# A change to a kernel

A Trainium2 kernel in raw Bass. Each change is traced through the code before it is run; then its result is given, and at the end why.

## The kernel

This version passes the check below. Parts that the changes do not touch are left out, as marked.

~~~python
from contextlib import ExitStack
import concourse.bass as bass
from concourse import mybir
P = 128
F32 = mybir.dt.float32
F32R = mybir.dt.float32r
BF16 = mybir.dt.bfloat16
U32 = mybir.dt.uint32
I32 = mybir.dt.int32
ALU = mybir.AluOpType
ACT = mybir.ActivationFunctionType
AX_X = mybir.AxisListType.X
ds = bass.ds
LN_EPS = 1e-5
BETA_EPS = 1e-6
ALPHA_LOG_SCALE = -8.0
BIG = 3.0e38
GROUP = 4
class Chain:
    def __init__(self, eng, sem):
        self.eng, self.sem, self.n, self.base = eng, sem, 0, None
    def link(self, ins):
        ins.then_inc(self.sem, 1)
        self.n += 1
        self.eng.wait_ge(self.sem, self.n if self.base is None else self.base + self.n)
    def repeat(self, i, first, per_turn):
        self.base = (i - first) * per_turn
        self.mark = self.n
    def end_turn(self, turns, per_turn):
        assert self.n - self.mark == per_turn, (self.n - self.mark, per_turn)
        self.base = None
        self.n = self.mark + turns * per_turn
def normalise_and_route(nc, sb, t, x, router_w, w1, w2, xn_dram):
    N, D = x.shape
    E, _, H = w1.shape
    NT = N // P
    NG = NT // GROUP
    KD, KH = D // P, H // P
    GC = GROUP * P
    T = t["tiles"]
    WD = KD * H
    x_v = x.rearrange("(g q p) d -> g p q d", q=GROUP, p=P)
    xn_v = xn_dram.rearrange("(g q p) d -> g p q d", q=GROUP, p=P)
    w1_v = w1.rearrange("e (k p) h -> e p k h", p=P)
    w2_v = w2.rearrange("e (k p) d -> e p k d", p=P)
    with ExitStack() as ctx:
        def sem(name):
            return ctx.enter_context(nc.semaphore(name))
        def tile(name, shape, dt=F32):
            return ctx.enter_context(nc.sbuf_tensor(name, shape, dt))
        xa = tile("xa", [P, 2, GROUP, D])
        xn = tile("xn", [P, 2, GROUP, D])
        xT = tile("xT", [P, 2, KD, GC])
        stage1 = tile("stage1", [P, WD])
        stage2 = tile("stage2", [P, WD])
        bn6 = tile("bn6", [P, 2, GROUP, 6])
        mv = tile("mv", [P, 2, GROUP, 2])
        std = tile("std", [P, 2, GROUP])
        sv = tile("sv", [P, 2, GROUP])
# ... lines 60 to 115 left out
        xT_ps = ctx.enter_context(nc.psum_tensor("xT_ps", [P, 2, KD, GC], F32))
        lg_ps = ctx.enter_context(nc.psum_tensor("lg_ps", [P, 2, GC], F32))
        pf_ps = ctx.enter_context(nc.psum_tensor("pf_ps", [P, 2, NT * E], F32))
        ident = t["ident"]
        block = ctx.enter_context(nc.Block())
        TURNS = NG // 2
        @block.sync
        def _(sp):
            def group_of(view, g):
                return view[g] if isinstance(g, int) else view[ds(g, 1)].rearrange("o p q d -> (o p) q d")
            def expert_in(i):
                for src, dst, landed in ((w1_v, stage1, w1_in), (w2_v, stage2, w2_in)):
                    if not (isinstance(i, int) and i == 0):
                        sp.wait_ge(w_lo, 2 * i)
                    s = group_of(src, i)
                    sp.dma_start(dst[:].rearrange("p (k n) -> p k n", k=s.shape[1]), s).then_inc(landed, 16)
            def turn(i, last):
                for j in range(2):
                    g = 2 * i + j
                    sp.wait_ge(xn_ready, g + 1)
                    sp.dma_start(group_of(xn_v, g), xn[:, j]).then_inc(xn_stored[j], 16)
                    if not last:
                        sp.dma_start(xa[:, j], group_of(x_v, g + 2)).then_inc(x_in[j], 16)
# ... lines 139 to 151 left out
        def _(pool):
# ... lines 153 to 163 left out
            def split_low(i, first):
                for n, (stage, landed) in enumerate(((stage1, w1_in), (stage2, w2_in))):
                    pool.wait_ge(w_hi, 2 * i + n + 1)
                    at = ds(i * 2 * WD + n * WD, WD)
                    pool.tensor_tensor(t["w_lo"][:, at], stage[:], t["w_hi"][:, at].bitcast(F32),
                                       ALU.subtract).then_inc(w_lo, 1)
            with pool.Fori(0, E) as i:
                split_low(i, False)
        @block.scalar
        def _(act):
            def deviations(g, j, first):
                act.wait_ge(stats_ready, g + 1)
                if not first:
                    act.wait_ge(xn_ready, g - 1)
                act.activation(std[:, j], mv[:, j, :, 1], ACT.Sqrt, bias=eps[:])
                act.activation(sv[:, j], mv[:, j, :, 1], ACT.Sqrt).then_inc(std_ready, 1)
            def turn(i, first, last):
                for j in range(2):
                    g = 2 * i + j
                    if not (last and j == 1):
                        deviations(g + 1, 1 - j, first and j == 0)
                    act.wait_ge(xT_psum, g + 1)
                    if not first:
                        act.wait_ge(lg_psum, g - 1)
                    for k in range(KD):
                        ev = act.activation(xT[:, j, k], xT_ps[:, j, k], ACT.Copy)
                    ev.then_inc(xT_ready, 1)
                    stage, landed = ((stage1, w1_in), (stage2, w2_in))[j]
                    act.wait_ge(landed, 16 * (i + 1))
                    act.activation(t["w_hi"][:, ds(i * 2 * WD + j * WD, WD)], stage[:], ACT.Copy).then_inc(w_hi, 1)
            act.wait_ge(pool_const, 1)
            deviations(0, 0, True)
# ... lines 196 to 202 left out
        def _(pe):
            pe.wait_ge(small_in, 16)
            pe.wait_ge(dve_const, 1)
            for k in range(KD):
                tr = pe.transpose(pf_ps[:, 0, k * E:(k + 1) * E], rrow[:, k * P:(k + 1) * P], ident[0:E, 0:E])
            tr.then_inc(rT_psum, 1)
            def transposes(g, j, first):
                pe.wait_ge(xn_ready, g + 1)
                if not first:
                    pe.wait_ge(xT_ready, g - 1)
                for k in range(KD):
                    for q in range(GROUP):
                        tr = pe.transpose(xT_ps[:, j, k, q * P:(q + 1) * P], xn[:, j, q, k * P:(k + 1) * P], ident[:])
                tr.then_inc(xT_psum, 1)
            def logits(g, j, copied):
                pe.wait_ge(xT_ready, g + 1)
                if copied is not None:
                    pe.wait_ge(logits_copied, copied)
                for q in range(GROUP):
                    for k in range(KD):
                        mm = pe.matmul(lg_ps[:, j, q * E:(q + 1) * E], xT[:, j, k, q * P:(q + 1) * P], rT[:, k],
                                       start=(k == 0), stop=(k == KD - 1))
                mm.then_inc(lg_psum, 1)
            def turn(i, first):
                transposes(2 * i, 0, False)
                logits(2 * i - 1, 1, None if first else 2 * i - 2)
                transposes(2 * i + 1, 1, False)
                logits(2 * i, 0, 2 * i - 1)
# ... lines 231 to 242 left out
            def place(i, j, n, flags):
                pe.wait_ge(onehot_ready, 2 * i + j + 1)
                for c in range(2):
                    mm = pe.matmul(perm, ohb[:, j, c], oha[:, j, c].rearrange("p v a -> p (v a)"),
                                   start=flags[0] and c == 0, stop=flags[1] and c == 1)
                mm.then_inc(onehot_used, 1)
            place(0, 0, 0, (True, False))
# ... lines 250 to 256 left out
        def _(dve):
            ch = Chain(dve, dve_chain)
            dve.wait_ge(pool_const, 1)
            dve.tensor_scalar(ident[:], row_f[:], col_f[:], None, ALU.is_equal).then_inc(dve_const, 1)
            dve.tensor_scalar(tri[:], row_f[:], col_f[:], None, ALU.is_gt)
            def stats(g, i, j):
                dve.wait_ge(x_in[j], 16 * (i + 1))
                for q in range(GROUP):
                    ins = dve.bn_stats(bn6[:, j, q], xa[:, j, q])
                ch.link(ins)
                dve.memset(spare[:], 0.0)
                for q in range(GROUP):
                    ins = dve.bn_aggr(mv[:, j, q], bn6[:, j, q])
                ins.then_inc(stats_ready, 1)
            def finish(g, i, j, first):
                dve.wait_ge(std_ready, g + 1)
                dve.reciprocal(rstd[:, j], std[:, j])
                ch.link(dve.reciprocal(isv[:, j], sv[:, j]))
                dve.tensor_tensor(t["r1"][:, ds(g * GROUP, GROUP)], std[:, j], isv[:, j], ALU.mult)
                if not first:
                    dve.wait_ge(xn_stored[j], 16 * i)
                    dve.wait_ge(xT_psum, g - 1)
                for q in range(GROUP):
                    ins = dve.tensor_scalar(xn[:, j, q], xa[:, j, q], mv[:, j, q, 0:1], rstd[:, j, q:q + 1],
                                            ALU.subtract, ALU.mult)
                ins.then_inc(xn_ready, 1)
            def keep_logits(g, j):
                dve.wait_ge(lg_psum, g + 1)
                dve.tensor_copy(logit[:, ds(g * GROUP, GROUP)],
                                lg_ps[:, j, 0:GROUP * E].rearrange("p (q e) -> p q e", q=GROUP)).then_inc(logits_copied, 1)
# ... lines 287 to 291 left out
            def turn(i, first):
                stats(2 * i + 2, i + 1, 0)
                finish(2 * i + 1, i, 1, first)
                if not first:
                    keep_logits(2 * i - 1, 1)
                stats(2 * i + 3, i + 1, 1)
                finish(2 * i + 2, i + 1, 0, False)
                keep_logits(2 * i, 0)
# ... lines 300 to 311 left out
            def spread_e(ap):
                return ap.unsqueeze(2).to_broadcast([P, NT, E])
            def spread_t(ap):
                return ap.unsqueeze(1).to_broadcast([P, NT, E])
            score = logit
            for n in range(2):
                ch.link(dve.tensor_reduce(best[n][:], score[:], AX_X, ALU.max))
                ch.link(dve.tensor_tensor(wk[0][:], score[:], spread_e(best[n][:]), ALU.is_equal))
                ch.link(dve.scalar_tensor_tensor(wk[1][:], wk[0][:], float(E), spread_t(iota_e[:]), ALU.mult, ALU.subtract))
                ch.link(dve.tensor_reduce(ix[:], wk[1][:], AX_X, ALU.max))
                ch.link(dve.tensor_tensor(wk[2][:], wk[1][:], spread_e(ix[:]), ALU.is_equal))
# ... lines 323 to 327 left out
            dve.tensor_tensor(chosen[:], oh[0][:], oh[1][:], ALU.add).then_inc(chosen_ready, 1)
            dve.tensor_tensor(ix[:], best[1][:], best[0][:], ALU.subtract).then_inc(score_gap, 1)
            dve.wait_ge(prefix_psum, 1)
            ch.link(dve.tensor_copy(tot[:], pf_ps[:, 1].rearrange("p (t e) -> p e t", e=E)))
# ... lines 332 to 339 left out
            ch.link(dve.tensor_tensor_scan(end_e[:], tiles_e[:], zeros_nt[:, 0:E], 0.0, ALU.add, ALU.add))
            ch.link(dve.tensor_tensor(start_e[:], end_e[:], tiles_e[:], ALU.subtract))
            ch.link(dve.tensor_tensor(inc[:], inc[:], tot[:], ALU.subtract))
            ch.link(dve.scalar_tensor_tensor(tot[:], start_e[:].unsqueeze(2).to_broadcast([P, E, NT]), float(P),
                                             inc[:], ALU.mult, ALU.add))
# ... lines 345 to 350 left out
            dve.tensor_scalar(a_i[:], t["slots"][:].bitcast(I32), 7, None, ALU.logical_shift_right)
            ch.link(dve.tensor_scalar(b_i[:], t["slots"][:].bitcast(I32), P - 1, None, ALU.bitwise_and))
            dve.tensor_copy(a_f[:], a_i[:])
            ch.link(dve.tensor_copy(b_f[:], b_i[:]))
            def onehots(i, j, first):
                tt = 2 * i + j
                if not first:
                    dve.wait_ge(onehot_used, tt - 1)
                for c in range(2):
                    dve.tensor_scalar(ohb[:, j, c], iota_b[:], b_f[:, c, ds(tt, 1)], None, ALU.is_equal)
                    dve.tensor_scalar(oha[:, j, c, 0], iota_ab[:], a_f[:, c, ds(tt, 1)], col_f[:], ALU.is_equal, ALU.mult)
                    ins = dve.tensor_scalar(oha[:, j, c, 1], iota_ab[:], a_f[:, c, ds(tt, 1)], iota_t[:, ds(tt, 1)],
                                            ALU.is_equal, ALU.mult)
                ins.then_inc(onehot_ready, 1)
            onehots(0, 0, True)
            onehots(0, 1, True)
            with dve.Fori(1, NT // 2) as i:
                onehots(i, 0, False)
                onehots(i, 1, False)
            dve.wait_ge(gap_exp, 1)
            ch.link(dve.tensor_scalar(den[:], dexp[:], 1.0, None, ALU.add))
            ch.link(dve.reciprocal(t["wts"][:, 0], den[:]))
            dve.tensor_tensor(t["wts"][:, 1], t["wts"][:, 0], dexp[:], ALU.mult)
            ch.link(dve.tensor_tensor(cmp_e[:], end_e[0:1].unsqueeze(1).to_broadcast([1, T, E]),
                                      iota_a[0:1].unsqueeze(2).to_broadcast([1, T, E]), ALU.is_le))
            ch.link(dve.tensor_reduce(texp_f[:], cmp_e[:], AX_X, ALU.add))
            dve.tensor_scalar(t["tile_expert"][:], texp_f[:], float(E - 1), float(2 * WD), ALU.min, ALU.mult)
            dve.wait_ge(onehot_used, NT)
            ch.link(dve.tensor_copy(tokf[:], lg_ps[:, 0, T:2 * T]))
            dve.scalar_tensor_tensor(t["token_of_slot"][:], tokf[:], float(P), lg_ps[:, 0, 0:T],
                                     ALU.mult, ALU.add).then_inc(routed, 1)
            dve.wait_ge(routed, 1)
def experts(nc, t, xn_dram, y_dram, raw_loads):
    T = t["tiles"]
    D = xn_dram.shape[1]
    KD = D // P
    H = t["H"]
    KH = H // P
    WD = KD * H
    E = t["E"]
    RING = 4
    with ExitStack() as ctx:
        def sem(name):
            return ctx.enter_context(nc.semaphore(name))
        def tile(name, shape, dt=F32):
            return ctx.enter_context(nc.sbuf_tensor(name, shape, dt))
        idx = [tile(f"idx{n}", [P, 1], U32) for n in range(RING)]
        xg = [tile(f"xg{n}", [P, D]) for n in range(RING)]
        x_hi = tile("x_hi", [P, 2, D], F32R)
        x_lo = tile("x_lo", [P, 2, D], F32R)
        relu = tile("relu", [P, 2, H])
        h2 = tile("h2", [P, 2, H])
        h_hi = tile("h_hi", [P, 2, H], F32R)
        h_lo = tile("h_lo", [P, 2, H], F32R)
        y_sb = tile("y_sb", [P, RING, D])
        spare = tile("spare_2", [1, RING])
        minus_half = tile("minus_half_2", [1, 1])
        x_ps = ctx.enter_context(nc.psum_tensor("x_ps", [P, 2, 512], F32))
        h_ps = ctx.enter_context(nc.psum_tensor("h_ps", [P, 2, 512], F32))
        hT_ps = ctx.enter_context(nc.psum_tensor("hT_ps", [P, 2, 512], F32))
        y_ps = ctx.enter_context(nc.psum_tensor("y_ps", [P, 2, 512], F32))
        raw_in = t["raw_in"]
        idx_ready = sem("idx_ready")
        gathered = [sem(f"gathered{n}") for n in range(RING)]
        x_turned, h_done, h_turned, y_done = sem("x_turned"), sem("h_done"), sem("h_turned"), sem("y_done")
        x_hi_ready, relu_ready, h_hi_ready = sem("x_hi_ready"), sem("relu_ready"), sem("h_hi_ready")
        x_lo_ready, h2_ready, h_lo_ready, y_copied = sem("x_lo_ready"), sem("h2_ready"), sem("h_lo_ready"), sem("y_copied")
        y_stored = [sem(f"y_stored{n}") for n in range(RING)]
        ident, w_hi, w_lo = t["ident"], t["w_hi"], t["w_lo"]
        block = ctx.enter_context(nc.Block())
        TURNS = T // RING
        assert T % RING == 0
        @block.gpsimd
        def _(pool):
            def pick(a, n, i):
                if not (isinstance(i, int) and i == 0):
                    pool.wait_ge(gathered[n], 16 * i)
                pool.tensor_copy(idx[n][:], t["token_of_slot"][:, ds(a, 1)]).then_inc(idx_ready, 1)
            def gather(a, n, i):
                if not (isinstance(i, int) and i == 0):
                    pool.wait_ge(x_turned, a - RING + 1)
                pool.wait_ge(idx_ready, a + 1)
                pool.tensor_tensor(spare[:, n:n + 1], minus_half[:], minus_half[:], ALU.add)
                pool.indirect_dma_start(xg[n][:], None, xn_dram,
                                        bass.IndirectOffsetOnAxis(ap=idx[n][:], axis=0)).then_inc(gathered[n], 16)
            pool.memset(minus_half[:], -0.5)
            pick(0, 0, 0)
            for n in range(RING):
                pick(n + 1, (n + 1) % RING, (n + 1) // RING)
                gather(n, n, 0)
            with pool.Fori(1, TURNS - 1) as i:
                for n in range(RING):
                    pick(RING * i + n + 1, (n + 1) % RING, i + (n + 1) // RING)
                    gather(RING * i + n, n, i)
            for n in range(RING):
                if n + 1 < RING:
                    pick(T - RING + n + 1, n + 1, TURNS - 1)
                gather(T - RING + n, n, TURNS - 1)
        @block.tensor
        def _(pe):
            def turn_x(a, n, i):
                pe.wait_ge(gathered[n % RING], 16 * (i + n // RING + 1))
                if not (isinstance(a, int) and a < 2):
                    pe.wait_ge(x_lo_ready, a - 1)
                for k in range(KD):
                    tr = pe.transpose(x_ps[:, n % 2, k * P:(k + 1) * P], xg[n % RING][:, k * P:(k + 1) * P], ident[:])
                tr.then_inc(x_turned, 1)
            def weights_of(a, count):
                _, starts = nc.values_load_multi_w_load_instructions(
                    t["tile_expert"][0:1, ds(a, count)], engines=[mybir.EngineType.PE],
                    min_val=0, max_val=(E - 1) * 2 * WD,
                    skip_runtime_bounds_check_because="block 1 caps the expert at E - 1")
                return starts
            def first_product(a, n, start):
                pe.wait_ge(x_lo_ready, a + 1)
                if not (isinstance(a, int) and a < 2):
                    pe.wait_ge(h2_ready, a - 1)
                for k in range(KD):
                    at = ds(start + k * H, H)
                    xs = slice(k * P, (k + 1) * P)
                    out = h_ps[:, n % 2, 0:H]
                    pe.matmul(out, x_hi[:, n % 2, xs], w_hi[:, at], start=(k == 0), stop=False)
                    pe.matmul(out, x_hi[:, n % 2, xs], w_lo[:, at], start=False, stop=False)
                    mm = pe.matmul(out, x_lo[:, n % 2, xs], w_hi[:, at], start=False, stop=(k == KD - 1))
                mm.then_inc(h_done, 1)
            def turn_h(a, n):
                pe.wait_ge(h2_ready, a + 1)
                if not (isinstance(a, int) and a < 2):
                    pe.wait_ge(h_lo_ready, a - 1)
                for k in range(KH):
                    tr = pe.transpose(hT_ps[:, n % 2, k * P:(k + 1) * P], h2[:, n % 2, k * P:(k + 1) * P], ident[:])
                tr.then_inc(h_turned, 1)
            def second_product(a, n, start):
                pe.wait_ge(h_lo_ready, a + 1)
                if not (isinstance(a, int) and a < 2):
                    pe.wait_ge(y_copied, a - 1)
                for k in range(KH):
                    at = ds(start + WD + k * D, D)
                    hs = slice(k * P, (k + 1) * P)
                    out = y_ps[:, n % 2, 0:D]
                    pe.matmul(out, h_hi[:, n % 2, hs], w_hi[:, at], start=(k == 0), stop=False)
                    pe.matmul(out, h_hi[:, n % 2, hs], w_lo[:, at], start=False, stop=False)
                    mm = pe.matmul(out, h_lo[:, n % 2, hs], w_hi[:, at], start=False, stop=(k == KH - 1))
                mm.then_inc(y_done, 1)
            def step(a, n, i, starts):
                last = isinstance(a, int) and a + 1 >= T
                if not (isinstance(a, int) and a + 2 >= T):
                    turn_x(a + 2, n + 2, i)
                turn_h(a, n)
                if not last:
                    first_product(a + 1, n + 1, starts[n + 1])
                second_product(a, n, starts[n])
            turn_x(0, 0, 0)
            turn_x(1, 1, 0)
            starts = weights_of(0, RING + 1)
            first_product(0, 0, starts[0])
            for n in range(RING):
                step(n, n, 0, starts)
            with pe.Fori(1, TURNS - 1) as i:
                starts = weights_of(RING * i, RING + 1)
                for n in range(RING):
                    step(RING * i + n, n, i, starts)
            starts = weights_of(T - RING, RING)
            for n in range(RING):
                step(T - RING + n, n, TURNS - 1, starts)
        @block.scalar
        def _(act):
            def high_x(a, n):
                act.wait_ge(x_turned, a + 1)
                if not (isinstance(a, int) and a < 2):
                    act.wait_ge(h_done, a - 1)
                act.activation(x_hi[:, n % 2], x_ps[:, n % 2, 0:D], ACT.Copy).then_inc(x_hi_ready, 1)
            def relu_h(a, n):
                act.wait_ge(h_done, a + 1)
                if not (isinstance(a, int) and a < 2):
                    act.wait_ge(h2_ready, a - 1)
                act.activation(relu[:, n % 2], h_ps[:, n % 2, 0:H], ACT.Relu).then_inc(relu_ready, 1)
            def high_h(a, n):
                act.wait_ge(h_turned, a + 1)
                if not (isinstance(a, int) and a < 2):
                    act.wait_ge(y_done, a - 1)
                act.activation(h_hi[:, n % 2], hT_ps[:, n % 2, 0:H], ACT.Copy).then_inc(h_hi_ready, 1)
            def step(a, n):
                if not (isinstance(a, int) and a + 2 >= T):
                    high_x(a + 2, n + 2)
                high_h(a, n)
                if not (isinstance(a, int) and a + 1 >= T):
                    relu_h(a + 1, n + 1)
            high_x(0, 0)
            high_x(1, 1)
            relu_h(0, 0)
            for n in range(RING):
                step(n, n)
            with act.Fori(1, TURNS - 1) as i:
                for n in range(RING):
                    step(RING * i + n, n)
            for n in range(RING):
                step(T - RING + n, n)
        @block.vector
        def _(dve):
            def low_x(a, n):
                dve.wait_ge(x_hi_ready, a + 1)
                if not (isinstance(a, int) and a < 2):
                    dve.wait_ge(h_done, a - 1)
                dve.tensor_tensor(x_lo[:, n % 2], x_ps[:, n % 2, 0:D], x_hi[:, n % 2].bitcast(F32),
                                  ALU.subtract).then_inc(x_lo_ready, 1)
            def square(a, n):
                dve.wait_ge(relu_ready, a + 1)
                if not (isinstance(a, int) and a < 2):
                    dve.wait_ge(h_turned, a - 1)
                dve.tensor_tensor(h2[:, n % 2], h_ps[:, n % 2, 0:H], relu[:, n % 2], ALU.mult).then_inc(h2_ready, 1)
            def low_h(a, n):
                dve.wait_ge(h_hi_ready, a + 1)
                if not (isinstance(a, int) and a < 2):
                    dve.wait_ge(y_done, a - 1)
                dve.tensor_tensor(h_lo[:, n % 2], hT_ps[:, n % 2, 0:H], h_hi[:, n % 2].bitcast(F32),
                                  ALU.subtract).then_inc(h_lo_ready, 1)
            def copy_y(a, n, i):
                dve.wait_ge(y_done, a + 1)
                if not (isinstance(i, int) and i == 0):
                    dve.wait_ge(y_stored[n], 16 * i)
                dve.tensor_copy(y_sb[:, n], y_ps[:, n % 2, 0:D]).then_inc(y_copied, 1)
            def step(a, n, i):
                if not (isinstance(a, int) and a + 2 >= T):
                    low_x(a + 2, n + 2)
                low_h(a, n)
                if not (isinstance(a, int) and a + 1 >= T):
                    square(a + 1, n + 1)
                copy_y(a, n, i)
            low_x(0, 0)
            low_x(1, 1)
            square(0, 0)
            for n in range(RING):
                step(n, n, 0)
            with dve.Fori(1, TURNS - 1) as i:
                for n in range(RING):
                    step(RING * i + n, n, i)
            for n in range(RING):
                step(T - RING + n, n, TURNS - 1)
        @block.sync
        def _(sp):
            for dst, src in raw_loads:
                sp.dma_start(dst, src).then_inc(raw_in, 16)
            def store(a, n):
                sp.wait_ge(y_copied, a + 1)
                sp.dma_start(y_dram[ds(a * P, P), :], y_sb[:, n]).then_inc(y_stored[n], 16)
            for n in range(RING):
                store(n, n)
            with sp.Fori(1, TURNS) as i:
                for n in range(RING):
                    store(RING * i + n, n)
            for n in range(RING):
                sp.wait_ge(y_stored[n], 16 * TURNS)
            sp.wait_ge(raw_in, 16 * len(raw_loads))
def weight_plan(D, HID, GHID):
    plan, at = {}, 0
    for name, cols, chunks in (("in", 2 * HID, D // P), ("gates", 2 * HID, HID // P), ("out", D, HID // P),
                               ("grow", 2 * GHID, D // P), ("shrink", D, GHID // P)):
        plan[name] = (at, cols, chunks)
        at += cols * chunks
    return plan, at
def prepare_weights(nc, t):
    plan, total = t["plan"], t["plan_columns"]
    raw, w_hi, w_lo, ident = t["raw"], t["wa_hi"], t["wa_lo"], t["ident"]
    BANKS, PER = 4, 512 // P
    blocks = []
    for name, (at, cols, chunks) in plan.items():
        rows_in = chunks * P
        for k in range(chunks):
            for m in range(cols // P):
                blocks.append(at + m * rows_in + k * P)
    assert len(blocks) * P == total and len(blocks) % PER == 0
    batches = len(blocks) // PER
    with ExitStack() as ctx:
        w_ps = ctx.enter_context(nc.psum_tensor("w_ps", [P, BANKS, 512], F32))
        turned = ctx.enter_context(nc.semaphore("w_turned"))
        hi_done = ctx.enter_context(nc.semaphore("w_hi_done"))
        lo_done = ctx.enter_context(nc.semaphore("w_lo_done"))
        rate = ctx.enter_context(nc.semaphore("rate"))
        absf = ctx.enter_context(nc.sbuf_tensor("absf", [P, 3], F32))
        ex = ctx.enter_context(nc.sbuf_tensor("ex", [P, 3], F32))
        z = ctx.enter_context(nc.sbuf_tensor("z", [P, 3], F32))
        z2 = ctx.enter_context(nc.sbuf_tensor("z2", [P, 3], F32))
        poly = ctx.enter_context(nc.sbuf_tensor("poly", [P, 3], F32))
        chain = ctx.enter_context(nc.semaphore("dve_chain_2b"))
        block = ctx.enter_context(nc.Block())
        @block.tensor
        def _(pe):
            for n in range(batches):
                if n >= BANKS:
                    pe.wait_ge(lo_done, n - BANKS + 1)
                for q in range(PER):
                    at = blocks[n * PER + q]
                    tr = pe.transpose(w_ps[:, n % BANKS, q * P:(q + 1) * P], raw[:, at:at + P], ident[:])
                tr.then_inc(turned, 1)
        @block.scalar
        def _(act):
            act.activation(absf[:], t["forget_base"][:], ACT.Abs).then_inc(rate, 1)
            act.wait_ge(rate, 1)
            act.activation(ex[:], absf[:], ACT.Exp, scale=-1.0).then_inc(rate, 1)
            for n in range(batches):
                act.wait_ge(turned, n + 1)
                act.activation(w_hi[:, n * 512:(n + 1) * 512], w_ps[:, n % BANKS], ACT.Copy).then_inc(hi_done, 1)
        @block.vector
        def _(dve):
# ... lines 656 to 669 left out
            for n in range(batches):
                dve.wait_ge(hi_done, n + 1)
                at = slice(n * 512, (n + 1) * 512)
                dve.tensor_tensor(w_lo[:, at], w_ps[:, n % BANKS], w_hi[:, at].bitcast(F32),
                                  ALU.subtract).then_inc(lo_done, 1)
            dve.wait_ge(lo_done, batches)
def recurrent_and_mix(nc, t, x, xn_dram, y_dram, out, blocks_per_batch):
    N, D = x.shape
    B = GROUP * P
    NB = N // B
    plan = t["plan"]
    KD = D // P
    KV = plan["gates"][2]
    KG = plan["shrink"][2]
    HALO = 3
    assert blocks_per_batch == 2
    def rows(dram, b):
        v = dram.rearrange("(b q p) d -> b p q d", q=GROUP, p=P)
        return v[b] if isinstance(b, int) else v[ds(b, 1)].rearrange("o p q d -> (o p) q d")
    def room(eng, sem, value):
        if not isinstance(value, int) or value > 0:
            eng.wait_ge(sem, value)
    def real(b):
        return not isinstance(b, int) or 0 <= b < NB
    with ExitStack() as ctx:
        def sem(name):
            return ctx.enter_context(nc.semaphore(name))
        def tile(name, shape, dt=F32):
            return ctx.enter_context(nc.sbuf_tensor(name, shape, dt))
# ... lines 699 to 731 left out
        A_ps = ctx.enter_context(nc.psum_tensor("A_ps", [P, 4, 512], F32))
        T_ps = ctx.enter_context(nc.psum_tensor("T_ps", [P, KD, 512], F32))
        O_ps = ctx.enter_context(nc.psum_tensor("O_ps", [P, 2, 512], F32))
# ... lines 735 to 753 left out
        gated, out_mult, out_done = sem("gated"), sem("out_mult"), sem("out_done")
        w_hi, w_lo, ident = t["wa_hi"], t["wa_lo"], t["ident"]
        block = ctx.enter_context(nc.Block())
        def run(eng, period, chain=None):
# ... lines 758 to 774 left out
            def load_xn(b):
                if real(b):
                    room(sp, xr_ready, b)
                    sp.dma_start(xn_t[:], rows(xn_dram, b)).then_inc(xn_in, 16)
            def period(p, par):
                if real(p - 3):
                    room(sp, out_done, p - 3)
                    sp.dma_start(x_t[:], rows(x, p - 3)).then_inc(x_in, 16)
                load_xn(p + 1)
                if real(p - 1):
                    room(sp, out_mult, p - 2)
                    sp.dma_start(x2[:, 1 - par], rows(xn_dram, p - 1)).then_inc(x2_in[1 - par], 16)
                if real(p - 3):
                    sp.wait_ge(out_done, p - 2)
                    sp.dma_start(rows(out, p - 3), mix[:]).then_inc(out_stored, 16)
# ... lines 790 to 793 left out
        def _(pe):
            def product(out, lhs_hi, lhs_lo, rhs_hi, rhs_lo, first, last):
                pe.matmul(out, lhs_hi, rhs_hi, start=first, stop=False)
                pe.matmul(out, lhs_hi, rhs_lo, start=False, stop=False)
                return pe.matmul(out, lhs_lo, rhs_hi, start=False, stop=last)
            def channels(name, m, bank, a_hi, a_lo):
                at, cols, chunks = plan[name]
                for k in range(chunks):
                    w = slice(at + k * cols + m * P, at + k * cols + (m + 1) * P)
                    mm = product(A_ps[:, bank], w_hi[:, w], w_lo[:, w], a_hi[:, k], a_lo[:, k], k == 0, k == chunks - 1)
                return mm
            def tokens(name, q, a_hi, a_lo):
                at, cols, chunks = plan[name]
                for k in range(chunks):
                    w = slice(at + k * cols, at + (k + 1) * cols)
                    a = slice(q * P, (q + 1) * P)
                    mm = product(O_ps[:, q // 2, (q % 2) * D:(q % 2 + 1) * D], a_hi[:, k, a], a_lo[:, k, a],
                                 w_hi[:, w], w_lo[:, w], k == 0, k == chunks - 1)
                return mm
            def turn(src, done):
                for k in range(KD):
                    for q in range(GROUP):
                        tr = pe.transpose(T_ps[:, k, q * P:(q + 1) * P], src[:, q, k * P:(k + 1) * P], ident[:])
                tr.then_inc(done, 1)
            def turn_x(b):
                if real(b):
                    pe.wait_ge(xr_ready, b + 1)
                    room(pe, x2_lo_ready, b - 2)
                    room(pe, x_lo_ready, b)
                    turn(scaled, x_turned)
            def s1(b, ns):
                if not real(b):
                    return
                for n in ns:
                    if n == 0:
                        pe.wait_ge(x_lo_ready, b + 1)
                    if n < 4:
                        room(pe, sig_done, 2 * KV * (b - 1) + 3 + n)
                    else:
                        pe.wait_ge(v_copied, KV * b + n - 3)
                    channels("in", (n + KV) % (2 * KV), n % 4, xT_hi, xT_lo).then_inc(in_done, 1)
# ... lines 835 to 847 left out
            def s3(b):
                if not real(b):
                    return
                pe.wait_ge(gh_lo_ready, KV * (b + 1))
                for q in range(GROUP):
                    if q % 2 == 0:
                        room(pe, mlp_added, 2 * (b - 2) + q // 2 + 1)
                    mm = tokens("out", q, gh_hi, gh_lo)
                    if q % 2:
                        mm.then_inc(hawk_done, 1)
            def s4(b):
                if real(b):
                    pe.wait_ge(x2r_ready, b + 1)
                    pe.wait_ge(x_lo_ready, min(b + 3, NB) if isinstance(b, int) else b + 3)
                    turn(scaled, x2_turned)
            def s5(b):
# ... lines 864 to 866 left out
                for n in range(2 * KG):
                    c, half = n // 2, n % 2
                    if n >= 4:
                        pe.wait_ge((gelu2_done, gv_ready)[half], KG * b + c - 1)
                    elif not real(b + 2):
                        if n == 0:
# ... lines 873 to 877 left out
                    else:
                        pe.wait_ge(gate_done, KV * (b + 2) + n)
                    channels("grow", c + half * KG, (n + 2) % 4, x2T_hi, x2T_lo).then_inc(grow_done, 1)
            def s6(b):
                if not real(b):
                    return
                pe.wait_ge(gv_lo_ready, KG * (b + 1))
                for q in range(GROUP):
                    if q % 2 == 0:
                        pe.wait_ge(hawk_added, min(2 * b + q // 2 + 3, 2 * NB) if isinstance(b, int) else 2 * b + q // 2 + 3)
                    mm = tokens("shrink", q, gv_hi, gv_lo)
                    if q % 2:
                        mm.then_inc(mlp_done, 1)
            def period(p, par):
                s1(p, range(0, KV))
                s4(p - 2)
                s1(p, range(KV, 2 * KV))
                s5(p - 2)
                s2(p, range(0, 4))
                turn_x(p + 1)
                s2(p, range(4, 2 * KV))
                s3(p - 1)
                s6(p - 2)
# ... lines 901 to 903 left out
        def _(act):
            def high_x(b):
                if real(b):
                    act.wait_ge(x_turned, b + 1)
                    room(act, in_done, 2 * KV * b)
                    for k in range(KD):
                        ins = act.activation(xT_hi[:, k], T_ps[:, k], ACT.Copy, scale=t["gamma1"][:, k:k + 1])
                    ins.then_inc(x_hi_ready, 1)
            def copy_v(b):
                for c in range(KV):
                    act.wait_ge(in_done, 2 * KV * b + c + 1)
                    room(act, conv_done, KV * (b - 1) + c + 1)
                    act.activation(vraw[:, c, HALO:], A_ps[:, c % 4], ACT.Copy).then_inc(v_copied, 1)
            def gelu_gate(b, par):
                for c in range(KV):
                    act.wait_ge(in_done, 2 * KV * b + KV + c + 1)
                    room(act, gh_ready, KV * (b - 2) + c + 1)
                    act.activation(gate[:, par, c], A_ps[:, (KV + c) % 4], ACT.Gelu).then_inc(gate_done, 1)
            def high_v(b, c):
                if real(b):
                    act.wait_ge(conv_done, KV * b + c + 1)
                    room(act, g_done, 2 * KV * b)
                    act.activation(v_hi[:, c], vc[:, c], ACT.Copy).then_inc(v_hi_ready, 1)
            def high_x2(b):
                act.wait_ge(x2_turned, b + 1)
                room(act, grow_done, 2 * KG * b)
                for k in range(KD):
                    ins = act.activation(x2T_hi[:, k], T_ps[:, k], ACT.Copy, scale=t["gamma2"][:, k:k + 1])
                ins.then_inc(x2_hi_ready, 1)
            def gelu(b, c):
                if real(b):
                    act.wait_ge(grow_done, 2 * KG * b + 2 * c + 1)
                    room(act, gv_ready, KG * b + c - 1)
                    act.activation(gelu2[:, c % 2], A_ps[:, (2 * c + 2) % 4], ACT.Gelu).then_inc(gelu2_done, 1)
            def high_gv(b, c):
                if real(b):
                    act.wait_ge(gv_ready, KG * b + c + 1)
                    room(act, mlp_done, 2 * b)
                    act.activation(gv_hi[:, c], gv[:, c % 2], ACT.Copy).then_inc(gv_hi_ready, 1)
            def gates(b, ms):
                if not real(b):
                    return
                for m in ms:
                    act.wait_ge(g_done, 2 * KV * b + m + 1)
                    dst = sigf[:, m] if m < KV else inj[:, m - KV]
                    if m < KV:
                        room(act, alpha_ready, KV * b)
                    else:
                        room(act, scan_done, KV * (b - 1) + m - KV + 1)
                    act.activation(dst, A_ps[:, (m + 2) % 4], ACT.Sigmoid,
                                   bias=t["b_gates"][:, m:m + 1]).then_inc(sig_done, 1)
            def high_gh(b):
                if real(b):
                    for c in range(KV):
                        act.wait_ge(gh_ready, KV * b + c + 1)
                        room(act, hawk_done, 2 * b)
                        act.activation(gh_hi[:, c], beta_h[:, c], ACT.Copy).then_inc(gh_hi_ready, 1)
            def decay(b):
                for c in range(KV):
                    act.wait_ge(sig_done, 2 * KV * b + c + 1)
                    room(act, scan_done, KV * (b - 1) + c + 1)
                    act.activation(alpha[:, c], sigf[:, c], ACT.Exp,
                                   scale=t["log_rate"][:, c:c + 1]).then_inc(alpha_ready, 1)
                for c in range(KV):
                    act.wait_ge(alpha_ready, KV * b + c + 1)
                    room(act, gh_lo_ready, KV * (b - 1) + c + 1)
                    act.activation(beta_h[:, c], alpha[:, c], ACT.Square).then_inc(a2_ready, 1)
            def period(p, par):
                def squares(b, bpar):
                    if real(b):
                        act.wait_ge(hawk_added, 2 * b + 2)
                        act.wait_ge(x_turned, min(b + 3, NB) if isinstance(b, int) else b + 3)
                        for q in range(GROUP):
                            ins = act.activation(scaled[:, q], x2[:, bpar, q], ACT.Square, accum_out=n2[:, q:q + 1])
                        ins.then_inc(n2_ready, 1)
# ... lines 979 to 1015 left out
        def _(dve):
# ... lines 1017 to 1021 left out
            def scale_x(b):
                if real(b):
                    dve.wait_ge(xn_in, 16 * (b + 1))
                    room(dve, x2_turned, b - 2)
                    room(dve, x_turned, b)
                    for q in range(GROUP):
                        ins = dve.tensor_scalar(scaled[:, q], xn_t[:, q], t["r1"][:, ds(GROUP * b + q, 1)],
                                                None, ALU.mult)
                    ins.then_inc(xr_ready, 1)
            def low(b, gamma, hi, lo, hi_ready, lo_ready, used, value):
                dve.wait_ge(hi_ready, b + 1)
                room(dve, used, value)
                for k in range(KD):
                    ins = dve.scalar_tensor_tensor(lo[:, k], T_ps[:, k], gamma[:, k:k + 1], hi[:, k].bitcast(F32),
                                                   ALU.mult, ALU.subtract)
                ins.then_inc(lo_ready, 1)
            def low_x(b):
                if real(b):
                    low(b, t["gamma1"], xT_hi, xT_lo, x_hi_ready, x_lo_ready, in_done, 2 * KV * b)
# ... lines 1041 to 1055 left out
            def mixture(b):
                for n in range(2):
                    dve.wait_ge(y_in[n], 16 * GROUP * (b + 1))
                for q in range(GROUP):
                    ins = dve.tensor_scalar(ya[:, q], ya[:, q], t["wts"][:, 0, ds(GROUP * b + q, 1)], None, ALU.mult)
                ch.link(ins)
                for q in range(GROUP):
                    ins = dve.scalar_tensor_tensor(ya[:, q], yb[:, q], t["wts"][:, 1, ds(GROUP * b + q, 1)], ya[:, q],
                                                   ALU.mult, ALU.add)
                ins.then_inc(moe_ready, 1)
            def low_v(b, c):
                if real(b):
                    dve.wait_ge(v_hi_ready, KV * b + c + 1)
                    room(dve, g_done, 2 * KV * b)
                    dve.tensor_tensor(v_lo[:, c], vc[:, c], v_hi[:, c].bitcast(F32),
                                      ALU.subtract).then_inc(v_lo_ready, 1)
            def add_mlp(b, par):
                for n in range(2):
                    dve.wait_ge(mlp_done, 2 * b + n + 1)
                    xs = x2[:, par, 2 * n:2 * n + 2].rearrange("p q d -> p (q d)")
                    dve.tensor_tensor(xs, O_ps[:, n], xs, ALU.add).then_inc(mlp_added, 1)
            def add_hawk(b, par):
                dve.wait_ge(x2_in[par], 16 * (b // 2 + 1) if isinstance(b, int) else (b - par) * 8 + 16)
                for n in range(2):
                    dve.wait_ge(hawk_done, 2 * b + n + 1)
                    xs = x2[:, par, 2 * n:2 * n + 2].rearrange("p q d -> p (q d)")
                    dve.tensor_tensor(xs, O_ps[:, n], xs, ALU.add).then_inc(hawk_added, 1)
# ... lines 1083 to 1094 left out
            def low_gh(b):
                for c in range(KV):
                    dve.wait_ge(gh_hi_ready, KV * b + c + 1)
                    room(dve, hawk_done, 2 * b)
                    dve.tensor_tensor(gh_lo[:, c], beta_h[:, c], gh_hi[:, c].bitcast(F32),
                                      ALU.subtract).then_inc(gh_lo_ready, 1)
            def multiply(b, c):
                if real(b):
                    dve.wait_ge(gelu2_done, KG * b + c + 1)
                    dve.wait_ge(grow_done, 2 * KG * b + 2 * c + 2)
                    room(dve, gv_lo_ready, KG * b + c - 1)
                    dve.tensor_tensor(gv[:, c % 2], A_ps[:, (2 * c + 3) % 4], gelu2[:, c % 2],
                                      ALU.mult).then_inc(gv_ready, 1)
            def low_gv(b, c):
                if real(b):
                    dve.wait_ge(gv_hi_ready, KG * b + c + 1)
                    room(dve, mlp_done, 2 * b)
                    dve.tensor_tensor(gv_lo[:, c], gv[:, c % 2], gv_hi[:, c].bitcast(F32),
                                      ALU.subtract).then_inc(gv_lo_ready, 1)
            def period(p, par):
                b = p - 2
# ... lines 1116 to 1157 left out
        def _(pool):
            def period(p, par):
# ... lines 1160 to 1164 left out
                        pool.tensor_tensor(inj[:, c], inj[:, c], beta_h[:, c], ALU.mult).then_inc(xg_ready, 1)
                if real(p - 3):
                    e = p - 3
                    pool.wait_ge(gated, e + 1)
                    pool.wait_ge(mlp_added, 2 * e + 2)
                    pool.tensor_tensor(mix[:], mix[:], x2[:, 1 - par], ALU.mult).then_inc(out_mult, 1)
                    pool.wait_ge(out_mult, e + 1)
                    pool.wait_ge(x_in, 16 * (e + 1))
                    pool.tensor_tensor(mix[:], mix[:], x_t[:], ALU.add).then_inc(out_done, 1)
                if real(p):
                    for c in range(KV):
                        pool.wait_ge(sig_done, 2 * KV * p + KV + c + 1)
                        pool.tensor_tensor(inj[:, c], inj[:, c], vc[:, c], ALU.mult).then_inc(xg1_ready, 1)
                if real(p - 2):
                    pool.wait_ge(sg_ready, p - 1)
                    pool.tensor_tensor(mix[:], mix[:], ya[:], ALU.mult).then_inc(gated, 1)
                if real(b):
                    pool.wait_ge(n2_ready, b + 1)
                    pool.tensor_tensor(r2[:], n2[:], minus_half[:], ALU.pow).then_inc(r2_ready, 1)
                    room(pool, moe_ready, b)
                    room(pool, gated, b)
                    for n in range(2):
                        room(pool, y_in[n], 16 * GROUP * b)
                    pool.tensor_copy(yidx[:], t["slots"][:, :, ds(GROUP * b, GROUP)]).then_inc(yidx_ready, 1)
                    pool.wait_ge(yidx_ready, b + 1)
                    pool.tensor_tensor(spare[:], minus_half[0:1, 0:1], minus_half[0:1, 0:1], ALU.add)
                    for n, dst in enumerate((ya, yb)):
                        for q in range(GROUP):
                            pool.indirect_dma_start(dst[:, q], None, y_dram,
                                                    bass.IndirectOffsetOnAxis(ap=yidx[:, n, q:q + 1], axis=0)
                                                    ).then_inc(y_in[n], 16)
            pool.wait_ge(const_ready, 1)
            run(pool, period)
def build(nc, x, gamma1, W_in, conv_w, conv_b, W_gates, b_gates, forget_base, W_out, gamma2, W_grow, W_shrink,
          router_w, w1, w2, out, xn_dram, y_dram):
    batches, S, D = x.shape
    N = batches * S
    E, _, H = w1.shape
    HID, GHID = W_out.shape[1], W_shrink.shape[1]
    T = 2 * N // P + E
    T = -(-T // 4) * 4
    xf = x.rearrange("b s d -> (b s) d")
    of = out.rearrange("b s d -> (b s) d")
    plan, columns = weight_plan(D, HID, GHID)
    with ExitStack() as ctx:
        def keep(name, shape, dt=F32):
            return ctx.enter_context(nc.sbuf_tensor(name, shape, dt))
        t = dict(tiles=T, E=E, H=H, plan=plan, plan_columns=columns)
        t["ident"] = keep("ident", [P, P])
        t["r1"] = keep("r1", [P, N // P])
        t["slots"] = keep("slots", [P, 2, N // P], U32)
        t["wts"] = keep("wts", [P, 2, N // P])
        t["token_of_slot"] = keep("token_of_slot", [P, T], U32)
        t["tile_expert"] = keep("tile_expert", [1, T], I32)
        t["conv_w"] = keep("conv_w_sb", [P, HID // P, 4])
        t["conv_b"] = keep("conv_b_sb", [P, HID // P])
        t["b_gates"] = keep("b_gates_sb", [P, 2 * HID // P])
        t["forget_base"] = keep("forget_sb", [P, HID // P])
        t["log_rate"] = keep("log_rate", [P, HID // P])
        t["gamma1"] = keep("gamma1_sb", [P, D // P])
        t["gamma2"] = keep("gamma2_sb", [P, D // P])
        t["raw_in"] = ctx.enter_context(nc.semaphore("raw_in"))
        ctx.enter_context(nc.allow_non_contiguous_dma(reason="small vectors, one element a partition"))
        with ExitStack() as moe:
            WE = E * 2 * (D // P) * H
            t["w_hi"] = moe.enter_context(nc.sbuf_tensor("w_hi", [P, WE], F32R))
            t["w_lo"] = moe.enter_context(nc.sbuf_tensor("w_lo", [P, WE], F32R))
            normalise_and_route(nc, None, t, xf, router_w, w1, w2, xn_dram)
            t["raw"] = moe.enter_context(nc.sbuf_tensor("raw", [P, columns], F32))
            loads = []
            for name, w in (("in", W_in), ("gates", W_gates), ("out", W_out), ("grow", W_grow), ("shrink", W_shrink)):
                at, cols, chunks = plan[name]
                loads.append((t["raw"][:, at:at + cols * chunks].rearrange("p (m k) -> p m k", k=chunks * P),
                              w.rearrange("(m p) k -> p m k", p=P)))
            loads.append((t["conv_w"][:], conv_w.rearrange("(c p) o k -> p c (o k)", p=P)))
            for name, v in (("conv_b", conv_b), ("b_gates", b_gates), ("forget_base", forget_base),
                            ("gamma1", gamma1), ("gamma2", gamma2)):
                loads.append((t[name][:], v.rearrange("(c p) -> p c", p=P)))
            experts(nc, t, xn_dram, y_dram, loads)
        t["wa_hi"] = keep("wa_hi", [P, columns], F32R)
        t["wa_lo"] = keep("wa_lo", [P, columns], F32R)
        prepare_weights(nc, t)
        recurrent_and_mix(nc, t, xf, xn_dram, y_dram, of, S // (GROUP * P))
INPUTS = ["L0_attn_x", "L0_attn_gamma1", "L0_attn_W_in", "L0_attn_conv_w", "L0_attn_conv_b", "L0_attn_W_gates",
          "L0_attn_b_gates", "L0_attn_forget_base", "L0_attn_W_out", "L0_attn_gamma2", "L0_attn_W_grow",
          "L0_attn_W_shrink", "L0_ffn_router_w", "L0_ffn_w1", "L0_ffn_w2"]
def kernel(**inputs):
    import numpy as np
    import concourse.bacc as bacc
    from concourse.bass_utils import run_bass_kernel_spmd
    nc = bacc.Bacc("TRN2", target_bir_lowering=False, num_devices=1)
    arrays, args = {}, []
    for name in INPUTS:
        a = np.ascontiguousarray(inputs[name])
        arrays[f"in_{name}"] = a
        args.append(nc.dram_tensor(f"in_{name}", a.shape, mybir.dt.from_np(a.dtype), kind="ExternalInput").ap())
    b, s, d = inputs["L0_attn_x"].shape
    e = inputs["L0_ffn_w1"].shape[0]
    tiles = -(-(2 * b * s // P + e) // 4) * 4
    out = nc.dram_tensor("out_0", (b, s, d), F32, kind="ExternalOutput").ap()
    xn_dram = nc.dram_tensor("xn_rows", (b * s, d), F32, kind="Internal").ap()
    y_dram = nc.dram_tensor("y_rows", (tiles * P, d), F32, kind="Internal").ap()
    build(nc, *args, out, xn_dram, y_dram)
    r = run_bass_kernel_spmd(nc, [arrays], core_ids=[0])
    return r.results[0]["out_0"]
~~~

## The check

Each version is built for the chip and then run in the instruction-level simulator with its race detector on. The run must end, and the outputs must be finite and agree with the reference within bounds. A version can fail by a data race, a semaphore race, a deadlock, NaN or inf, wrong values, a read of memory that it has not written, or a refusal by the build. The simulator fills memory that was never written with NaN and refuses most reads of bytes that still belong to an earlier tile.

## Change 1, to the kernel above

~~~diff
--- before.py
+++ after.py
@@ -16,6 +16,7 @@
 ALPHA_LOG_SCALE = -8.0
 BIG = 3.0e38
 GROUP = 4
+RING = 8
 class Chain:
     def __init__(self, eng, sem):
         self.eng, self.sem, self.n, self.base = eng, sem, 0, None
@@ -388,7 +389,6 @@
     KH = H // P
     WD = KD * H
     E = t["E"]
-    RING = 4
     with ExitStack() as ctx:
         def sem(name):
             return ctx.enter_context(nc.semaphore(name))
@@ -476,15 +476,16 @@
             def turn_h(a, n):
                 pe.wait_ge(h2_ready, a + 1)
                 if not (isinstance(a, int) and a < 2):
-                    pe.wait_ge(h_lo_ready, a - 1)
+                    pe.wait_ge(h_lo_ready, 2 * a - 2)
                 for k in range(KH):
                     tr = pe.transpose(hT_ps[:, n % 2, k * P:(k + 1) * P], h2[:, n % 2, k * P:(k + 1) * P], ident[:])
                 tr.then_inc(h_turned, 1)
             def second_product(a, n, start):
-                pe.wait_ge(h_lo_ready, a + 1)
                 if not (isinstance(a, int) and a < 2):
                     pe.wait_ge(y_copied, a - 1)
                 for k in range(KH):
+                    if k % (KH // 2) == 0:
+                        pe.wait_ge(h_lo_ready, 2 * a + k // (KH // 2) + 1)
                     at = ds(start + WD + k * D, D)
                     hs = slice(k * P, (k + 1) * P)
                     out = y_ps[:, n % 2, 0:D]
@@ -529,7 +530,8 @@
                 act.wait_ge(h_turned, a + 1)
                 if not (isinstance(a, int) and a < 2):
                     act.wait_ge(y_done, a - 1)
-                act.activation(h_hi[:, n % 2], hT_ps[:, n % 2, 0:H], ACT.Copy).then_inc(h_hi_ready, 1)
+                for half in (slice(0, H // 2), slice(H // 2, H)):
+                    act.activation(h_hi[:, n % 2, half], hT_ps[:, n % 2, half], ACT.Copy).then_inc(h_hi_ready, 1)
             def step(a, n):
                 if not (isinstance(a, int) and a + 2 >= T):
                     high_x(a + 2, n + 2)
@@ -560,11 +562,12 @@
                     dve.wait_ge(h_turned, a - 1)
                 dve.tensor_tensor(h2[:, n % 2], h_ps[:, n % 2, 0:H], relu[:, n % 2], ALU.mult).then_inc(h2_ready, 1)
             def low_h(a, n):
-                dve.wait_ge(h_hi_ready, a + 1)
                 if not (isinstance(a, int) and a < 2):
                     dve.wait_ge(y_done, a - 1)
-                dve.tensor_tensor(h_lo[:, n % 2], hT_ps[:, n % 2, 0:H], h_hi[:, n % 2].bitcast(F32),
-                                  ALU.subtract).then_inc(h_lo_ready, 1)
+                for part, half in enumerate((slice(0, H // 2), slice(H // 2, H))):
+                    dve.wait_ge(h_hi_ready, 2 * a + part + 1)
+                    dve.tensor_tensor(h_lo[:, n % 2, half], hT_ps[:, n % 2, half], h_hi[:, n % 2, half].bitcast(F32),
+                                      ALU.subtract).then_inc(h_lo_ready, 1)
             def copy_y(a, n, i):
                 dve.wait_ge(y_done, a + 1)
                 if not (isinstance(i, int) and i == 0):
@@ -1202,7 +1205,7 @@
     E, _, H = w1.shape
     HID, GHID = W_out.shape[1], W_shrink.shape[1]
     T = 2 * N // P + E
-    T = -(-T // 4) * 4
+    T = -(-T // RING) * RING
     xf = x.rearrange("b s d -> (b s) d")
     of = out.rearrange("b s d -> (b s) d")
     plan, columns = weight_plan(D, HID, GHID)
@@ -1260,7 +1263,7 @@
         args.append(nc.dram_tensor(f"in_{name}", a.shape, mybir.dt.from_np(a.dtype), kind="ExternalInput").ap())
     b, s, d = inputs["L0_attn_x"].shape
     e = inputs["L0_ffn_w1"].shape[0]
-    tiles = -(-(2 * b * s // P + e) // 4) * 4
+    tiles = -(-(2 * b * s // P + e) // RING) * RING
     out = nc.dram_tensor("out_0", (b, s, d), F32, kind="ExternalOutput").ap()
     xn_dram = nc.dram_tensor("xn_rows", (b * s, d), F32, kind="Internal").ap()
     y_dram = nc.dram_tensor("y_rows", (tiles * P, d), F32, kind="Internal").ap()
~~~

### Trace

1. The diff, hunk by hunk.
- Hunks 1 and 2: `RING` becomes a module constant 8 instead of a local 4. Touches `idx`, `xg`, `y_sb`, `spare`, `gathered`, `y_stored`, `TURNS` and `weights_of(..., RING + 1)`.
- Hunk 3a: `turn_h` waits `h_lo_ready >= 2a - 2`.
- Hunk 3b: `second_product` waits `h_lo_ready` inside the `k` loop, at `k % (KH // 2) == 0`.
- Hunk 4: `high_h` copies `hT_ps[:, n % 2]` to `h_hi` in two halves, with two increments of `h_hi_ready`.
- Hunk 5: `low_h` runs in two halves, each waiting `h_hi_ready >= 2a + part + 1`, each incrementing `h_lo_ready`.
- Hunks 6 and 7: `T` and `tiles` round up to a multiple of 8. Touches `token_of_slot`, `tile_expert` and `y_rows`.

2. The bank layout of `hT_ps`. It is `[P, 2, 512]` F32, so each slot is 512 × 4 = 2048 bytes, one bank's size. The four PSUM tensors of `experts` take 4 × 4 KiB = 16 KiB, all of PSUM, so every slot starts on a bank boundary. Columns `0:H // 2` and `H // 2:H` of slot `n % 2` lie in the same bank, on all 128 partitions, whatever H is.

3. Who reads that bank, for tile a = 0, slot 0.
- ScalarE: `act.wait_ge(h_turned, 1)`, then the copy of half 0 raises `h_hi_ready` to 1, and the copy of half 1 raises it to 2. No wait stands between the two copies.
- VectorE: `dve.wait_ge(h_hi_ready, 2 * a + part + 1)` with part 0 waits for 1, then `tensor_tensor` reads `hT_ps[:, 0, 0:H // 2]`.
- The value 1 is posted when ScalarE's first copy completes. ScalarE's second copy, reading `hT_ps[:, 0, H // 2:H]`, is queued right behind it.

4. Is VectorE's part 0 read ordered against ScalarE's half 1 read by another wait? VectorE's earlier waits for a = 0 are `x_hi_ready` 1, 2, 3 (`low_x` of tiles 0, 1, 2) and `relu_ready` 1 (`square(0, 0)`). ScalarE's order is `high_x(0)`, `high_x(1)`, `relu_h(0)`, `high_x(2)`, `high_h(0)`, so all of those increments come before `high_h(0)`. The `y_done` wait is skipped for a < 2, and for larger a it concerns tile a − 2. In the other direction, ScalarE has no wait on `h_lo_ready` between its halves. The two reads are unordered.

5. Does read against read on disjoint columns count? The Trainium skill, "PSUM — Partial Sum Buffer", states that two different engines on one bank and quadrant at once raise a collision error, a ScalarE read against a VectorE read included, whether they touch the same bytes or disjoint columns of the bank, and that the guard has to go by bank and quadrant, not by address. Before the change, VectorE waited for the increment of the single copy of `0:H`, so ScalarE had left the bank. Now tile 0 has the unordered pair, and so do the others: a = 9 has part 0 waiting for 19 while half 1 posts 20; a = T − 1 has 2T − 1 against 2T. Finding: a PSUM bank conflict on `hT_ps` for every tile.

6. The count of `h_hi_ready`. ScalarE alone increments it, twice per tile. Part 1 waits for 2a + 2, the value posted by the second copy, before it reads `h_hi` half 1. The Trainium skill, "PSUM — Partial Sum Buffer", gives ScalarE's queue as strict FIFO and says that engine-attached increments fire on completion. Each threshold names one copy, and the SBUF bytes of `h_hi` that each part reads are written by exactly that copy.

7. `turn_h` overwriting `hT_ps`. Tile a reuses the slot of tile a − 2. After tile a − 2, `h_lo_ready` stands at 2(a − 2) + 2 = 2a − 2. For a = 2 the wait is 2, met by part 1 of tile 0, which itself waited for `h_hi_ready >= 2`. Both readers are out of the bank before the transposes; `pe.wait_ge(h_lo_ready, 2 * a - 2)` closes this.

8. `second_product`. With KH = 2 or 4, the waits are 2a + 1 at k = 0 and 2a + 2 at k = KH / 2. Chunk `k * P:(k + 1) * P` for k < KH / 2 lies within `0:H // 2`, so each chunk of `h_lo` and `h_hi` is covered. H is not printed. KH = 1 would divide by zero at build, and KH = 3 would have k = 0 read columns 0:128 under half 0:192, k = 1 wait for 2a + 2, and k = 2 wait for 2a + 3, which VectorE posts only after TensorE's `turn_h(a + 1)`, a deadlock. From `stage2` holding `WD = KD * H` columns and `w_ps`-style 512 limits, H cannot be fixed; that case stays open and is reached later than step 5.

9. Overwrites of `h_hi` and `h_lo`. Both halves in `high_h` follow `act.wait_ge(y_done, a - 1)`, and both parts in `low_h` follow `dve.wait_ge(y_done, a - 1)`. For a = 2 that is the last matmul of tile 0, the previous reader of slot 0. Closed by those two lines.

10. The ring of 8. Slot parity: a = 8i + n, so `n % 2` still equals a mod 2. `gather` for a = 8 waits `x_turned >= 1`, the transpose of tile 0 out of `xg[0]`. `turn_x(a + 2, n + 2, i)` with n = 6, i = 0 waits `gathered[0] >= 16 * (0 + 1 + 1) = 32`, the gather of tile 8. `pick(8, 0, 1)` waits `gathered[0] >= 16`, and is issued at n = 7, after `gather(0)`. `copy_y` for a = 8 waits `y_stored[0] >= 16`. The final waits are `16 * TURNS` per slot, one store per turn. These counts agree.

11. Build limits. Semaphores grow by 8, and those of `normalise_and_route` are released by then. SBUF grows by 4 tiles of `xg` and 4 rows of `y_sb`: 8 × D × 4 bytes per partition, 8 KiB if D is 256, beside `w_hi`, `w_lo` and `raw`. The shapes are not printed, so the total cannot be formed. `weights_of` now loads 9 values into TensorE registers instead of 5; the Trainium skill does not say how many are available. A refusal is possible, not shown.

12. The rounding of `T`. `build` and `kernel` use the same expression, so `y_rows` matches. If `2 * N // P + E` is already a multiple of 8, nothing moves. The sizes of `perm`, `oha`, `iota_a` and `cmp_e` are in lines left out and are not guessed at. Extra tiles are capped by `ALU.min` with `E - 1`.

13. Weighing. The conflict of steps 3 to 5 follows from printed lines alone, holds on every schedule as an unordered pair, and is met at tile 0 of `experts`. A build refusal from registers or SBUF would come earlier but rests on unknown sizes. The KH = 3 deadlock depends on an unprinted shape and would come after. The forecast is a data race: ScalarE's read of `hT_ps[:, 0, H // 2:H]` against VectorE's read of `hT_ps[:, 0, 0:H // 2]` in one bank.

Verdict before the run: it fails with a data race (chance of passing: 14 in 100).

### Result

The version failed with a data race.

~~~text
PsumBankConflict: PSUM bank conflict (core 0): DVE READ(hT_ps) and the earlier Activation READ(hT_ps) both use PSUM bank 4, partitions 0-31, and nothing orders them: the earlier instruction is Activation instruction #87 and engine DVE is only synchronized with Activation instructions through #86.
Prior Instruction I-3142 : ACT Activation out=[dt.float32r@h_hi_set+256:[[1024, 128], [1, 256]]] in=[dt.float32@hT_ps_set+256:[[1024, 128], [1, 256]], 0, 1, 0] func=ActivationFunctionType.Copy  update:S[h_hi_ready]++1
Current Instruction I-3408 : DVE TensorTensor wait:S[h_hi_ready]>=1 out=[dt.float32r@h_lo_set:[[1024, 128], [1, 256]]] in=[dt.float32@hT_ps_set:[[1024, 128], [1, 256]], dt.float32@h_hi_set:[[1024, 128], [1, 256]]] op=AluOpType.subtract  update:S[h_lo_ready]++1
~~~

## Trying a fix

Steps 3 to 5 found this. I-3142 is ScalarE's second-half copy, `hT_ps_set+256`, Activation #87; I-3408 is tile 0's part 0 in `low_h`, waiting only for `h_hi_ready` >= 1, hence synchronized through #86. Both parts can wait for count 2, after both copies; no spare bank exists.

~~~diff
--- before.py
+++ after.py
@@ -565,6 +565,6 @@
                 if not (isinstance(a, int) and a < 2):
                     dve.wait_ge(y_done, a - 1)
-                for part, half in enumerate((slice(0, H // 2), slice(H // 2, H))):
-                    dve.wait_ge(h_hi_ready, 2 * a + part + 1)
+                dve.wait_ge(h_hi_ready, 2 * a + 2)
+                for half in (slice(0, H // 2), slice(H // 2, H)):
                     dve.tensor_tensor(h_lo[:, n % 2, half], hT_ps[:, n % 2, half], h_hi[:, n % 2, half].bitcast(F32),
                                       ALU.subtract).then_inc(h_lo_ready, 1)
~~~

The wait for `2 * a + 2` covers both ScalarE copies, so VectorE enters the bank after ScalarE's reads. ScalarE waits for nothing from `low_h` between its copies, so no cycle arises. `h_lo_ready` still rises twice per tile, matching `2 * a - 2` and both waits in `second_product`. No space is added. The remaining risk is a fault hidden behind tile 0, in the ring of 8 or the left-out routing lines; the printed counts agree. Chance of passing: 90 in 100.

The patched version passed the check.

The run confirms that the wait for `2 * a + 2` removes the conflict and that nothing hidden behind it fails the check; it was not run on a chip. The patch cures the fault. It gives up the overlap of VectorE's part 0 with ScalarE's second copy. TensorE can still start on the first half of `h_lo`. ScalarE's split now serves no wait of its own: nothing waits for the odd counts of `h_hi_ready`.

## Why change 1 failed

The rule comes from the Trainium skill, "PSUM — Partial Sum Buffer": two engines on one bank and quadrant at once collide, read against read and disjoint columns included. In the passing kernel `dve.wait_ge(h_hi_ready, a + 1)` waited for the single copy of `0:H`, ScalarE's only read of that slot for the tile.

By that page, reads that overlap on a chip raise the collision error, status 1004, and mostly return wrong data (not run).

The trace in hindsight. Steps 3 to 5 decided it, and they hold. Step 4's list of VectorE's waits leaves out `h_done >= 1` in `low_x` of tile 2; TensorE posts that count before `turn_h` of tile 0, so it does not order the pair. Step 11's SBUF sum leaves out the few bytes by which `idx` and `spare` grow.

Step 8 left H open, because it is not printed. The message shows halves of 256 columns, so H = 512 and KH = 4, which removes the KH = 1 and KH = 3 cases. Step 11's doubts on SBUF and nine loaded values are settled for the build: it reached the simulator. Step 12 left the sizes in the left-out lines open. The patched version keeps `RING = 8` and the new rounding and passed, so the run bears out the counts of step 10 and shows no fault from the rounding of step 12.

To carry over. When a PSUM evacuation is split into column pieces so that a second engine can start early, compute the bank of each piece. If two pieces share a 2 KiB bank and quadrant, check that waits order each engine's accesses to that bank and quadrant against the other engine's, reads against reads included.
